# Last batch's tail reworked: residual added on the tensor engine, separate banks for the FFN, and a new placement of the final PV and row-sum matmuls

A Trainium2 kernel in raw Bass, reviewed for correctness before it was run.

## The reference

~~~python
import numpy as np
import jax
import jax.numpy as jnp
def _softmax(x, axis=-1):
    return jax.nn.softmax(x, axis=axis)
def _gelu(x):
    return jax.nn.gelu(x, approximate=True)
def _silu(x):
    return jax.nn.silu(x)
def _sigmoid(x):
    return jax.nn.sigmoid(x)
def _layernorm(x, axis=-1, eps=1e-05):
    m = jnp.mean(x, axis=axis, keepdims=True)
    v = jnp.var(x, axis=axis, keepdims=True)
    return (x - m) / jnp.sqrt(v + eps)
def _scatter_add(tgt, idx, src, axis=0):
    return tgt.at[idx].add(src)
def _segment_sum(src, seg, n):
    return jax.ops.segment_sum(src, seg, n)
kernel_name = 'mk_seq_postln_d1_jaxref_r4_151869'
def setup_inputs(seed: int=0):
    np.random.seed(seed)
    _w = jnp.asarray
    def _L0_attn_setup():
        import jax, jax.numpy as jnp
        import numpy as np
        D = 512
        HQ = 16
        HKV = 4
        HEAD_DIM = D // HQ
        REP = HQ // HKV
        key = jax.random.key(seed)
        kx, kq, kk, kv, ko = jax.random.split(key, 5)
        B, S = (2, 512)
        scale = 1.0 / np.sqrt(D)
        return {'x': jax.random.normal(kx, (B, S, D), dtype=jnp.float32), 'Wq': jax.random.normal(kq, (D, HQ * HEAD_DIM), dtype=jnp.float32) * scale, 'Wk': jax.random.normal(kk, (D, HKV * HEAD_DIM), dtype=jnp.float32) * scale, 'Wv': jax.random.normal(kv, (D, HKV * HEAD_DIM), dtype=jnp.float32) * scale, 'Wo': jax.random.normal(ko, (D, D), dtype=jnp.float32) * scale}
    _L0_attn_in = _L0_attn_setup()
    def _L0_ffn_setup():
        import jax, jax.numpy as jnp
        import numpy as np
        QMAX = 127.0
        QMIN = -128.0
        key = jax.random.key(seed)
        k1, k2, k3 = jax.random.split(key, 3)
        B, N, D, O = (4, 1024, 512, 512)
        x = jax.random.normal(k1, (B, N, D), dtype=jnp.float32)
        weight = jax.random.normal(k2, (O, D), dtype=jnp.float32)
        bias = jax.random.normal(k3, (O,), dtype=jnp.float32)
        return {'x': x, 'weight': weight, 'bias': bias}
    _L0_ffn_in = _L0_ffn_setup()
    _d = {'L0_attn_x': _L0_attn_in['x'], 'L0_attn_Wq': _L0_attn_in['Wq'], 'L0_attn_Wk': _L0_attn_in['Wk'], 'L0_attn_Wv': _L0_attn_in['Wv'], 'L0_attn_Wo': _L0_attn_in['Wo'], 'L0_ffn_weight': _L0_ffn_in['weight'], 'L0_ffn_bias': _L0_ffn_in['bias']}
    _x0 = _d['L0_attn_x']
    _d['L0_attn_x'] = jax.random.normal(jax.random.fold_in(jax.random.key(seed), 1), (8, 512, 512), dtype=_x0.dtype)
    del _x0
    return _d
def reference(L0_attn_x, L0_attn_Wq, L0_attn_Wk, L0_attn_Wv, L0_attn_Wo, L0_ffn_weight, L0_ffn_bias):
    def _L0_attn_ref(x, Wq, Wk, Wv, Wo):
        import jax, jax.numpy as jnp
        import numpy as np
        D = 512
        HQ = 16
        HKV = 4
        HEAD_DIM = D // HQ
        REP = HQ // HKV
        B, S, _ = x.shape
        q = (x @ Wq).reshape(B, S, HQ, HEAD_DIM).transpose(0, 2, 1, 3)
        k = (x @ Wk).reshape(B, S, HKV, HEAD_DIM).transpose(0, 2, 1, 3)
        v = (x @ Wv).reshape(B, S, HKV, HEAD_DIM).transpose(0, 2, 1, 3)
        k = jnp.repeat(k, REP, axis=1)
        v = jnp.repeat(v, REP, axis=1)
        scores = jnp.einsum('bhqd,bhkd->bhqk', q, k) / jnp.sqrt(jnp.asarray(HEAD_DIM, dtype=x.dtype))
        attn = jax.nn.softmax(scores, axis=-1)
        out = jnp.einsum('bhqk,bhkd->bhqd', attn, v)
        out = out.transpose(0, 2, 1, 3).reshape(B, S, HQ * HEAD_DIM)
        return out @ Wo
    def _L0_ffn_ref(x, weight, bias):
        import jax, jax.numpy as jnp
        import numpy as np
        QMAX = 127.0
        QMIN = -128.0
        w_max = jnp.clip(jnp.max(jnp.abs(weight), axis=1, keepdims=True), 1e-08, None)
        w_scale = w_max / QMAX
        w_q = jnp.clip(jnp.round(weight / w_scale), QMIN, QMAX).astype(jnp.int8)
        w_scale = w_scale.squeeze(1).astype(jnp.float32)
        x_max = jnp.max(jnp.abs(x), axis=2, keepdims=True)
        x_scale = jnp.maximum(x_max / QMAX, 1e-12)
        x_q = jnp.clip(jnp.round(x / x_scale), QMIN, QMAX).astype(jnp.int8)
        acc = jnp.einsum('bnd,od->bno', x_q.astype(jnp.int32), w_q.astype(jnp.int32))
        y = acc.astype(jnp.float32) * x_scale.astype(jnp.float32) * w_scale[None, None, :]
        y = y + bias
        return y.astype(x.dtype)
    x = L0_attn_x
    x = _layernorm(x + _L0_attn_ref(x, L0_attn_Wq, L0_attn_Wk, L0_attn_Wv, L0_attn_Wo), axis=-1)
    x = _layernorm(x + _L0_ffn_ref(x, L0_ffn_weight, L0_ffn_bias), axis=-1)
    return x
_drawn_inputs = setup_inputs
def setup_inputs(seed=0):
    import zlib
    import numpy as np
    out = dict(_drawn_inputs(seed))
    spreads = {}
    factors = {}
    for name, (base, spread) in spreads.items():
        noise = np.random.default_rng([zlib.crc32(name.encode()), seed]).standard_normal(out[name].shape)
        drawn = base * np.exp(spread * noise) if base else spread * noise
        out[name] = jnp.asarray(drawn.astype(out[name].dtype))
    for name, factor in factors.items():
        out[name] = (out[name] * factor).astype(out[name].dtype)
    return out
~~~

## The kernel before

This version passed the check below.

Parts that the change does not touch are left out, as marked.

~~~python
from contextlib import ExitStack
import concourse.bass as bass
from concourse import mybir
F32 = mybir.dt.float32
F32R = mybir.dt.float32r
BF16 = mybir.dt.bfloat16
F16 = mybir.dt.float16
ALU = mybir.AluOpType
ACT = mybir.ActivationFunctionType
AX_X = mybir.AxisListType.X
P = 128
HEAD = 32
NKV = 4
LN_EPS = 1e-5
QMAX = 127.0
QMIN = -128.0
ROUND = 12582912.0
HALF_BITS = 0x4200
HALF_AT, HALF_STEP = 3.0, 512.0
K, Q0, V, VT, Q1, Q2, Q3 = 4, 5, 6, 7, 8, 9, 10
FRONT = 11
SPLIT_AT = {0: 0, 1: 1, 2: 2, 3: 3, K: 4, Q0: 5, Q1: 6, Q2: 7, Q3: 8}
SPLITS = 9
Q_JOB = (Q0, Q1, Q2, Q3)
LEAD = 24
RING = 6
FIRST_LEAD = 16
FIRST_Q2_AFTER = (1, 5, 7, 9)
PV_STEPS, PV_LAG = 2, 15
MIDDLE = dict(
# ... lines 31 to 61 left out
FIRST = dict(
# ... lines 63 to 76 left out
LAST = dict(
# ... lines 78 to 110 left out
WO_HI_ACT = (0, 1, 3, 5)
WO_LO_DVE = (0, 5, 7, 8)
WEIGHT_DVE = (3, 21, 34, 39)
WEIGHT_T_PE = (9, 27, 43, 44)
WEIGHT_LOAD_SP = (0, 4, 19, 34)
DIAGONAL_DVE, SPREAD_SCALES = 44, 48
LAST_WO_PE = (45, 57, 59)
LAST_STEPS = dict(res1=0, rstd1=0, norm1=4, maxx=6, round=7, bias=7, xqt=8, xq=9, ffn=10, rescale=12, res2=14,
                  rstd2=15, norm2=15)
LAST_TILE = 2
LAST_TAIL = [(step, t) for _, t, step in sorted((at + t * LAST_TILE, t, step) for t in range(4) for step, at in LAST_STEPS.items())]
def attention_ffn_kernel(nc, x, wq, wk, wv, wo, w_ffn, bias_ffn, out):
    B, S, D = x.shape
    KC = D // P
    QT = S // P
    GROUPS = D // (NKV * HEAD)
    STEPS = GROUPS * QT
    UNITS = STEPS * NKV
    SCALE = float(HEAD) ** -0.5
    STACK = 3 * HEAD
    STACK_M = STACK + 2
    STACKED = 16 * 3 * NKV
    ADDS = NKV * (QT - 1)
    PASSES = 3 * KC
    assert (D, S, GROUPS, QT, KC) == (512, 512, 4, 4, 4) and B % 2 == 0
    with ExitStack() as ctx:
        def sb(name, shape, dt=F32):
            return ctx.enter_context(nc.sbuf_tensor(name, shape, dt))
        def bank(name, n=1):
            return ctx.enter_context(nc.psum_tensor(name, [P, n, 512], F32))
        def sem(name):
            return ctx.enter_context(nc.semaphore(name))
# ... lines 143 to 168 left out
        stack_mark = sb("stack_mark", [P, 3])
        x_scale = sb("x_scale", [P, QT, 3])
        w_stat = x_scale[:].rearrange("p t n -> p (t n)").rearrange("p (n c) -> p n c", c=KC)
        s_bank, st_bank = bank("s_bank", 2), bank("st_bank", 2)
        o_bank, z_bank, front_bank, tail_bank = (bank(n)[:, 0, :] for n in ("o_bank", "z_bank", "front_bank", "tail_bank"))
        y_sb, round_sb, z_sb = (sb(n, [P, D]) for n in ("y_sb", "round_sb", "z_sb"))
        xq_tok = round_sb[:, 0:D // 2].bitcast(BF16)
        xq_sb = sb("xq_sb", [P, KC, P], BF16)
        tail_sets = [dict(y=y_sb[:], xn=x_tok[:, t, :], z=z_sb[:], xq=xq_sb[:], bank=tail_bank) for t in range(QT)]
        last_sets = [dict(y=x_tok[:, t, :], xn=probs[:, 0, t, :], z=probs[:, 1, t, :],
                          xq=probs[:, 3, t, 0:D // 2].bitcast(BF16).rearrange("p (c t) -> p c t", c=KC),
                          bank=(front_bank, s_bank[:, 0, :], s_bank[:, 1, :], tail_bank)[t]) for t in range(QT)]
        first_bank = {0: front_bank, 1: tail_bank, 2: s_bank[:, 0, :], 3: s_bank[:, 1, :], K: st_bank[:, 0, :],
                      Q0: st_bank[:, 1, :], V: o_bank, VT: front_bank, Q1: tail_bank, Q2: o_bank}
        first_parts = {V: probs[:, 2, 0:1, :], Q1: probs[:, 2, 1:3, :], Q2: probs[:, 3, 0:2, :]}
        wq_raw, wkv_raw, wo_raw = probs[:, 0], probs[:, 1], prob_sum[:]
        w_turn = (y_sb[:], round_sb[:])
        consts_set, ident_set = sem("consts_set"), sem("ident_set")
        wq_in, wo_in, bias_in = (sem(n) for n in ("wq_in", "wo_in", "bias_in"))
        wf_in = [sem(f"wf_in{o}") for o in range(KC)]
        wkv_in = (sem("wk_in"), sem("wv_in"))
# ... lines 190 to 213 left out
        out_done, out_stored = sem("out_done"), sem("out_stored")
        def wait(eng, s, value):
            if not (isinstance(value, int) and value <= 0):
                eng.wait_ge(s, value)
# ... lines 218 to 227 left out
        def before(b, p, i):
            return (b, p, i - 1) if i else (b - 1, 1 - p, GROUPS - 1)
        def buffers(b, t):
            return last_sets[t] if isinstance(b, int) and b == B - 1 else tail_sets[t]
        def slot_of(b, i):
            return (b * GROUPS + i) % RING
        def is_last(b):
            return isinstance(b, int) and b == B - 1
        def stack_heads(eng, heads, dst, parts, done):
            for j in heads:
                for r, part in enumerate(parts):
                    eng.dma_start(dst[r * HEAD:(r + 1) * HEAD, j, :].bitcast(F32),
                                  part[j * HEAD:(j + 1) * HEAD, :]).then_inc(done, 16)
        def first_stack_k(eng, j):
            eng.wait_ge(front_lo, SPLIT_AT[K] + 1)
# ... lines 243 to 250 left out
        def _(pe):
            maxes, o_groups = [0], [0, 0]
            tail_uses = dict(wo=0, ffn=0, open=False)
            def share(part, parts):
                return range(PASSES * part // parts, PASSES * (part + 1) // parts)
            def passes(dst, a_hi, a_lo, b_hi, b_lo, numbers):
                for n in numbers:
                    c, m = divmod(n, 3)
                    left, right = ((a_hi, b_hi), (a_hi, b_lo), (a_lo, b_hi))[m]
                    last = nc.tensor.matmul(dst, left(c), right(c), start=(n == 0), stop=(n == PASSES - 1))
                return last
            def front_job(b, f, to, v_parts, numbers=range(PASSES)):
                if f < K:
                    pe.wait_ge(x_tok_in[f], b * 16 + 16)
                    for c in range(KC):
                        last = nc.tensor.transpose(to[:, c * P:(c + 1) * P], x_tok[:, f, c * P:(c + 1) * P], ident[:])
                elif f == VT:
                    for t in range(QT):
                        last = nc.tensor.transpose(to[:, t * P:(t + 1) * P], v_parts[:, 0, t * P:(t + 1) * P], ident[:])
# ... lines 270 to 277 left out
                if numbers.stop == PASSES:
                    last.then_inc(front_done, 1)
            def front_in_turn(b, f, part, parts):
                if part == 0:
                    if f in (VT, Q1):
                        wait(pe, front_hi, b * FRONT + f)
                    else:
                        wait(pe, front_lo, b * SPLITS + (SPLIT_AT[Q0] + 1 if f == V else SPLIT_AT[f]))
                    if isinstance(b, int) and b == 0:
                        pe.wait_ge(wq_lo_done, GROUPS)
                front_job(b, f, front_bank, k_parts, share(part, parts) if f >= K and f != VT else range(PASSES))
            def scores(b, p, i, j, qt):
# ... lines 290 to 292 left out
                elif qt == 0:
                    pe.wait_ge(q_stacked[i], (b + 1) * STACKED)
                    if i == 0 and j == 0:
                        pe.wait_ge(k_stacked, (b + 1) * STACKED)
                wait(pe, max_done, b * UNITS + (i * NKV + j) * QT + qt - 1)
                nc.tensor.matmul(s_bank[:, qt % 2, :], q_stack[0:STACK, i, j, qt * P:(qt + 1) * P],
                                 k_stack[0:STACK, p, j, :], start=True, stop=True).then_inc(s_done, 1)
            def scores_t(b, p, u):
                i, kt, j = u // (QT * NKV), u // NKV % QT, u % NKV
                if kt == 0 and j == 0:
                    pe.wait_ge(m_stacked[i], (b + 1) * 32)
                wait(pe, exp_done, b * UNITS + u - 1)
                nc.tensor.matmul(st_bank[:, j % 2, :], k_stack[0:STACK_M, p, j, kt * P:(kt + 1) * P],
                                 q_stack[0:STACK_M, i, j, :], start=True, stop=True).then_inc(st_done, 1)
            def pv(b, p, s):
                i, kt = divmod(s, QT)
                if s == 0:
                    pe.wait_ge(front_hi, b * FRONT + VT + 1)
                    if isinstance(b, int) and b == 0:
                        pe.wait_ge(front_lo, SPLIT_AT[Q2] + 1)
                if kt == 0:
                    wait(pe, scaled_done, b * GROUPS + i)
                    pe.wait_ge(ml_done, maxes[0])
                    o_groups[0] += 1
                o_groups[1] += 1
                pe.wait_ge(exp_done, b * UNITS + (s + 1) * NKV)
                for j in range(NKV):
                    rows = slice(j * HEAD, (j + 1) * HEAD)
                    last = nc.tensor.matmul(o_bank[rows, :], v_tok[:, p, kt, rows], probs[:, kt, j, :],
                                            start=(kt == 0), stop=(kt == QT - 1), skip_group_check=True)
                last.then_inc(pv_done, 1)
            def sums(b, i):
                wait(pe, o_lo_done, b * GROUPS + i)
                apart = is_last(b) and i == GROUPS - 1
                pe.wait_ge(sum_done, (b * GROUPS + i) * ADDS + ADDS - (2 * NKV if apart else 0))
                addends = (prob_sum[:], probs[:, QT - 2], probs[:, QT - 1]) if apart else (prob_sum[:],)
                for n, addend in enumerate(addends):
                    for j in range(NKV):
                        last = nc.tensor.matmul(z_bank[j * HEAD:(j + 1) * HEAD, :], ones[:, 0:HEAD], addend[:, j, :],
                                                start=(n == 0), stop=(n == len(addends) - 1), skip_group_check=True)
                last.then_inc(z_done, 1)
            def max_t(b, i):
                assert o_groups[1] == o_groups[0] * QT
                wait(pe, scaled_done, o_groups[0])
                if b == 0 and i == 0:
                    pe.wait_ge(front_lo, SPLIT_AT[Q2] + 1)
                pe.wait_ge(max_done, b * UNITS + (i + 1) * QT * NKV)
                nc.tensor.transpose(o_bank[0:NKV * QT, 0:P], row_max[:, i % 2, :], ident[:]).then_inc(mt_done, 1)
                maxes[0] += 1
            def out_proj(b, t, bank, numbers):
                groups = range(numbers.start // 3, (numbers.stop + 2) // 3)
                pe.wait_ge(o_hi_done, b * GROUPS + groups.stop)
                pe.wait_ge(o_lo_done, b * GROUPS + groups.stop)
                tile = slice(t * P, (t + 1) * P)
                last = passes(bank, lambda g: o_hi[:, slot_of(b, g), tile], lambda g: o_lo[:, slot_of(b, g), tile],
                              lambda g: wo_hi[:, g, :], lambda g: wo_lo[:, g, :], numbers)
                if numbers.stop == PASSES:
                    last.then_inc(wo_done, 1)
            def take_tail_bank():
                assert not tail_uses["open"]
                wait(pe, y_done, tail_uses["wo"])
                wait(pe, z2_done, tail_uses["ffn"])
            def out_proj_in_turn(b, t, part, parts):
                if part == 0:
                    assert tail_uses["wo"] == b * QT + t
                    take_tail_bank()
                    tail_uses["wo"] += 1
                out_proj(b, t, tail_bank, share(part, parts))
                tail_uses["open"] = part < parts - 1
            def last_out_proj(t, first, end):
                if first == 0:
                    if t == 0:
                        pe.wait_ge(front_lo, B * SPLITS)
                    elif t < QT - 1:
                        pe.wait_ge(max_done, B * UNITS)
                    else:
                        take_tail_bank()
                out_proj(B - 1, t, last_sets[t]["bank"], range(3 * first, 3 * end))
            def xq_transpose(b, t):
                w = buffers(b, t)
                pe.wait_ge(round_done, b * QT + t + 1)
                low = w["y"].bitcast(F16).rearrange("p (n h) -> p h n", h=2)[:, 0, :]
                for c in range(KC):
                    last = nc.tensor.transpose(w["bank"].bitcast(F16)[:, c * P:(c + 1) * P], low[:, c * P:(c + 1) * P],
                                               ident_half[:])
                last.then_inc(xqt_done, 1)
            def ffn(b, t):
                w = buffers(b, t)
# ... lines 381 to 387 left out
                for c in range(KC):
                    last = nc.tensor.matmul(w["bank"], w["xq"][:, c, :], w_int[:, c, :], start=(c == 0), stop=(c == KC - 1))
                last.then_inc(ffn_done, 1)
            def spread_scales():
                pe.wait_ge(ident_set, 3)
                pe.wait_ge(w_diag_done, KC)
                pe.wait_ge(w_t_read, KC)
                for o in range(KC):
                    last = nc.tensor.matmul(tail_bank[:, o * P:(o + 1) * P], ones[:], y_sb[:, o * P:(o + 1) * P],
                                            start=True, stop=True)
                last.then_inc(w_bcast, 1)
            def weight_transpose(o):
                pe.wait_ge(w_clipped, o + 1)
                wait(pe, w_t_read, o)
                for c in range(KC):
                    last = nc.tensor.transpose(tail_bank[:, c * P:(c + 1) * P], w_turn[o % 2][:, c * P:(c + 1) * P], ident[:])
                last.then_inc(w_t_done, 1)
            def segment(b, p, front, tail):
                plan = plan_of(front, tail)
                for u in range(UNITS):
                    s, j = divmod(u, NKV)
                    scores_t(b, p, u)
                    for lead in leads_of(b, p, u):
                        scores(*lead)
                    for first in range(0, STEPS, PV_STEPS):
                        for n in range(first, first + PV_STEPS):
                            if u == first * NKV + PV_LAG:
                                pv(b, p, n)
                            if u + UNITS == first * NKV + PV_LAG and tail:
                                pv(b - 1, 1 - p, n)
                    if u in plan["sums_pe"]:
                        i = plan["sums_pe"].index(u)
                        if i or tail:
                            gb, _, gi = before(b, p, i)
                            sums(gb, gi)
                    if u in plan["max_pe"]:
# ... lines 424 to 455 left out
            for n in range(FIRST_LEAD):
                scores(0, 0, 0, n // QT, n % QT)
                if n in FIRST_Q2_AFTER:
                    front_job(0, Q2, first_bank[Q2], None, share(FIRST_Q2_AFTER.index(n), len(FIRST_Q2_AFTER)))
            max_t(0, 0)
            segment(0, 0, front=True, tail=False)
            for b in range(1, B - 1):
                segment(b, b % 2, front=True, tail=True)
            segment(B - 1, 1, front=False, tail=True)
            for first in range(0, STEPS, PV_STEPS):
                for n in range(first, first + PV_STEPS):
                    if first * NKV + PV_LAG >= UNITS:
                        pv(B - 1, 1, n)
            sums(B - 1, GROUPS - 1)
            for t in range(QT - 1):
                last_out_proj(t, 2, 3)
            last_out_proj(QT - 1, 0, 3)
            for t in range(QT):
                last_out_proj(t, 3, 4)
            for step, t in LAST_TAIL:
                if step == "xqt":
                    xq_transpose(B - 1, t)
                if step == "ffn":
                    ffn(B - 1, t)
        @block.scalar
        def _(act):
            def front_part(b, p, f, source, parts):
                act.wait_ge(front_done, b * FRONT + f + 1)
                if f < K:
# ... lines 485 to 489 left out
                else:
                    last = nc.scalar.copy(parts[:, 0, :].bitcast(F32R), source)
                last.then_inc(front_hi, 1)
            def front_in_turn(b, p, f):
                if f in Q_JOB:
                    n = Q_JOB.index(f)
                    wait(act, q_stacked[n - 1], (b + (n > 0)) * STACKED)
                if f == K:
                    wait(act, k_stacked, b * STACKED)
                if f == V:
                    act.wait_ge(k_stacked, (b + 1) * STACKED)
# ... lines 501 to 510 left out
            def exp(b, u):
                i, kt, j = u // (QT * NKV), u // NKV % QT, u % NKV
                if j == 0:
                    wait(act, pv_done, b * STEPS + u // NKV - 3)
                    wait(act, sum_done, (b * GROUPS + i - 1) * ADDS + (NKV, NKV, 2 * NKV, 3 * NKV)[kt])
                    if isinstance(b, int) and b == 0 and i == 0:
                        act.wait_ge(*((wq_lo_done, GROUPS), (wkv_lo_done, 2), (q_stacked[1], STACKED),
                                      (q_stacked[2], STACKED))[kt])
                act.wait_ge(st_done, b * UNITS + u + 1)
                nc.scalar.activation(probs[:, kt, j, :], st_bank[:, j % 2, :], ACT.Exp, scale=SCALE).then_inc(exp_done, 1)
            def inverse(b, i):
                wait(act, norm_done, b * GROUPS + i)
                act.wait_ge(z_done, b * GROUPS + i + 1)
                nc.scalar.activation(inv_sum[:], z_bank, ACT.Ln).then_inc(ln_done, 1)
                act.wait_ge(ln_done, b * GROUPS + i + 1)
                nc.scalar.activation(inv_sum[:], inv_sum[:], ACT.Exp, scale=-1.0).then_inc(inv_done, 1)
            def max_hi(b, i):
                wait(act, m_stacked[i - 1], (b + (i > 0)) * 32)
                act.wait_ge(mt_done, b * GROUPS + i + 1)
                nc.scalar.mul(neg_max[:, 0, :].bitcast(F32R), o_bank[0:NKV * QT, 0:P], -1.0).then_inc(mh_done, 1)
            def o_split_hi(b, i):
                n = b * GROUPS + i
                act.wait_ge(norm_done, n + 1)
                if n >= RING:
                    act.wait_ge(wo_done, ((n - RING) // GROUPS + 1) * QT)
                nc.scalar.copy(o_hi[:, slot_of(b, i), :], z_bank).then_inc(o_hi_done, 1)
            def normalize1(b, t):
                w = buffers(b, t)
                act.wait_ge(rs1_done, b * QT + t + 1)
                if not is_last(b):
                    act.wait_ge(front_done, min(b + 2, B - 1) * FRONT + t + 1)
                nc.scalar.activation(w["xn"], w["y"], ACT.Identity, bias=rs1[:, t, 2:3], scale=rs1[:, t, 1:2]).then_inc(xn_done, 1)
            def round_x(b, t):
                w, n = buffers(b, t), b * QT + t
                act.wait_ge(xinv_done, n + 1)
                if n == 0:
                    act.wait_ge(w_t_done, KC)
                wait(act, xq_turned, min(n, (B - 1) * QT) * 16)
                to, bias = (w["y"], ROUND + HALF_BITS) if is_last(b) else (round_sb[:], ROUND)
                nc.scalar.activation(to, w["xn"], ACT.Copy, bias=bias, scale=x_scale[:, t, 2:3]).then_inc(round_done, 1)
            def unround_x(b, t):
                n = b * QT + t
                act.wait_ge(round_done, n + 1)
                nc.scalar.activation(xq_tok, round_sb[:], ACT.Copy, bias=-ROUND).then_inc(unround_done, 1)
            def xq_evacuate(b, t):
                w = buffers(b, t)
                act.wait_ge(xqt_done, t + 1)
                nc.scalar.activation(w["xq"], w["bank"].bitcast(F16)[:, 0:D].rearrange("p (c t) -> p c t", c=KC), ACT.Copy,
                                     bias=-HALF_AT * HALF_STEP, scale=HALF_STEP).then_inc(xqt_read, 1)
            def normalize2(b, t):
                w = buffers(b, t)
                act.wait_ge(rs2_done, b * QT + t + 1)
                nc.scalar.activation(w["z"], w["z"], ACT.Identity, bias=rs2[:, t, 2:3], scale=rs2[:, t, 1:2]).then_inc(out_done, 1)
            def segment(b, p, front, tail):
                plan = plan_of(front, tail)
                for u in range(UNITS):
# ... lines 567 to 584 left out
                    for t in range(QT):
# ... lines 586 to 593 left out
                        if not tail and u == WEIGHT_T_PE[t] + 1:
                            act.wait_ge(w_t_done, t + 1)
                            nc.scalar.activation(w_int[:, :, t * P:(t + 1) * P], tail_bank.rearrange("p (c o) -> p c o", c=KC), ACT.Copy,
                                                 bias=-ROUND).then_inc(w_t_read, 1)
                        if not tail and u == WO_HI_ACT[t]:
                            act.wait_ge(wo_in, 16 * NKV)
                            nc.scalar.copy(wo_hi[:, t, :], wo_raw[:, t, :]).then_inc(wo_hi_done, 1)
                    if not tail and u == SPREAD_SCALES + 1:
                        act.wait_ge(w_bcast, 1)
                        nc.scalar.copy(w_scale[:], tail_bank).then_inc(w_t_read, 1)
            nc.scalar.preload_act_table_set("natural_log_exp_and_others")
            first_front(0)
# ... lines 606 to 618 left out
            first_front(Q1)
            first_front(Q2)
            max_hi(0, 0)
            segment(0, 0, front=True, tail=False)
            for b in range(1, B - 1):
                segment(b, b % 2, front=True, tail=True)
            segment(B - 1, 1, front=False, tail=True)
            inverse(B - 1, GROUPS - 1)
            o_split_hi(B - 1, GROUPS - 1)
            for step, t in LAST_TAIL:
                if step == "norm1":
                    normalize1(B - 1, t)
                if step == "round":
                    round_x(B - 1, t)
                if step == "xq":
                    xq_evacuate(B - 1, t)
                if step == "norm2":
                    normalize2(B - 1, t)
        @block.vector
        def _(dve):
            def front_part(b, f, source, parts):
# ... lines 640 to 644 left out
                else:
                    last = nc.vector.tensor_tensor(parts[:, 1, :].bitcast(F32R), source, parts[:, 0, :], ALU.subtract)
                last.then_inc(front_lo, 1)
            def first_front(f):
                front_part(0, f, first_bank[f], first_parts.get(f, k_parts if f == K else q_parts))
# ... lines 650 to 659 left out
            def row_maxima(b, p, i, j, qt):
                if j == 0 and qt == 0:
                    wait(dve, mt_done, b * GROUPS + i - 1)
                dve.wait_ge(s_done, b * UNITS + (i * NKV + j) * QT + qt + 1)
                nc.vector.tensor_reduce(row_max[:, i % 2, j * QT + qt:j * QT + qt + 1], s_bank[:, qt % 2, :],
                                        AX_X, ALU.max).then_inc(max_done, 1)
# ... lines 666 to 670 left out
            def correct(b, i):
                dve.wait_ge(inv_done, b * GROUPS + i + 1)
                wait(dve, norm_done, b * GROUPS + i)
                nc.vector.scalar_tensor_tensor(out=z_bank, in0=z_bank, scalar=-1.0, in1=inv_sum[:], op0=ALU.mult,
                                               op1=ALU.mult).then_inc(correct_done, 1)
            def scale_o(b, i):
                dve.wait_ge(pv_done, b * STEPS + (i + 1) * QT)
                dve.wait_ge(inv_done, b * GROUPS + i + 1)
                dve.wait_ge(correct_done, b * GROUPS + i + 1)
                nc.vector.tensor_tensor(inv_sum[:], o_bank, inv_sum[:], ALU.mult).then_inc(scaled_done, 1)
            def normalize(b, i):
                dve.wait_ge(scaled_done, b * GROUPS + i + 1)
                nc.vector.scalar_tensor_tensor(out=z_bank, in0=z_bank, scalar=2.0, in1=inv_sum[:], op0=ALU.add,
                                               op1=ALU.mult).then_inc(norm_done, 1)
            def o_split_lo(b, i):
                n = b * GROUPS + i
                dve.wait_ge(o_hi_done, n + 1)
                nc.vector.tensor_tensor(o_lo[:, slot_of(b, i), :], z_bank, o_hi[:, slot_of(b, i), :].bitcast(F32),
                                        ALU.subtract).then_inc(o_lo_done, 1)
            def residual1(b, t):
                w, n = buffers(b, t), b * QT + t
                if is_last(b):
                    dve.wait_ge(x_tok_in[t], B * 16 + 16)
                else:
                    dve.wait_ge(x_res_in, n * 16 + 16)
                wait(dve, wo_done, n + 1)
                nc.vector.tensor_tensor(w["y"], w["bank"], w["y"], ALU.add).then_inc(y_done, 1)
            def statistics(t, source, mv, done):
                nc.vector.bn_stats(stats[:, t, :], source)
                dve.drain()
                nc.vector.bn_aggr(mv[:, t, :], stats[:, t, :]).then_inc(done, 1)
            def statistics1(b, t):
                dve.wait_ge(y_done, b * QT + t + 1)
                statistics(t, buffers(b, t)["y"], mv1, mv1_done)
            def scale_of_x(b, t):
                n = b * QT + t
                dve.wait_ge(xn_done, n + 1)
                nc.vector.tensor_reduce(x_scale[:, t, 0:1], buffers(b, t)["xn"], AX_X, ALU.max,
                                        apply_absolute_value=True).then_inc(xmax_done, 1)
                dve.wait_ge(xmax_done, n + 1)
                nc.vector.tensor_scalar(x_scale[:, t, 1:2], x_scale[:, t, 0:1], 1.0 / QMAX, 1e-12, ALU.mult,
                                        ALU.max).then_inc(xsc_done, 1)
                dve.wait_ge(xsc_done, n + 1)
# ... lines 714 to 719 left out
            def residual2(b, t):
# ... lines 721 to 723 left out
                if not is_last(b):
                    wait(dve, out_stored, n * 16)
                nc.vector.tensor_tensor(w["z"], w["bank"], w["xn"], ALU.add).then_inc(z2_done, 1)
            def statistics2(b, t):
                dve.wait_ge(z2_done, b * QT + t + 1)
                statistics(t, buffers(b, t)["z"], mv2, mv2_done)
            def prepare_weight(o):
                raw = w_turn[o % 2]
                dve.wait_ge(wf_in[o], 16)
                nc.vector.tensor_reduce(w_stat[:, 0, o:o + 1], raw, AX_X, ALU.max,
                                        apply_absolute_value=True).then_inc(w_max_done, 1)
                dve.wait_ge(w_max_done, o + 1)
                nc.vector.tensor_scalar(w_stat[:, 1, o:o + 1], w_stat[:, 0, o:o + 1], 1e-8, 1.0 / QMAX, ALU.max,
# ... lines 737 to 791 left out
            for n, value in enumerate((-0.5, LN_EPS, -1.0)):
                last = nc.vector.memset(small[:, n:n + 1], value)
            last.then_inc(consts_set, 1)
            nc.vector.memset(ones[:], 1.0).then_inc(consts_set, 1)
            nc.vector.memset(k_stack[STACK:P, :, :, :].bitcast(F32), 1.0).then_inc(consts_set, 1)
            first_front(0)
# ... lines 798 to 813 left out
            max_lo(0, 0)
            segment(0, 0, front=True, tail=False)
            for b in range(1, B - 1):
                segment(b, b % 2, front=True, tail=True)
            segment(B - 1, 1, front=False, tail=True)
            correct(B - 1, GROUPS - 1)
            scale_o(B - 1, GROUPS - 1)
            normalize(B - 1, GROUPS - 1)
            o_split_lo(B - 1, GROUPS - 1)
            for step, t in LAST_TAIL:
                if step == "res1":
                    residual1(B - 1, t)
                    statistics1(B - 1, t)
                if step == "maxx":
                    scale_of_x(B - 1, t)
                if step == "rescale":
                    rescale(B - 1, t)
                if step == "res2":
                    residual2(B - 1, t)
                    statistics2(B - 1, t)
        @block.gpsimd
        def _(pool):
            def add_probs(b, s, j):
                i, kt = divmod(s, QT)
                if kt == 1:
                    if b == 0 and i == 0:
                        pool.wait_ge(wo_lo_done, GROUPS)
                    wait(pool, z_done, b * GROUPS + i)
                    first = probs[:, 0, j, :]
                else:
                    pool.wait_ge(sum_done, (b * GROUPS + i) * ADDS + (kt - 2) * NKV + j + 1)
                    first = prob_sum[:, j, :]
                pool.wait_ge(exp_done, b * UNITS + s * NKV + j + 1)
                nc.gpsimd.tensor_tensor(prob_sum[:, j, :], first, probs[:, kt, j, :], ALU.add).then_inc(sum_done, 1)
            def inv_std(n, t, mv, mv_done, rs, done):
                pool.wait_ge(mv_done, n + 1)
# ... lines 850 to 855 left out
            def add_bias(b, t):
# ... lines 857 to 859 left out
                pool.wait_ge(round_done, n + 1)
                nc.gpsimd.tensor_tensor(xn, xn, bias[:], ALU.add).then_inc(xb_done, 1)
            def segment(b, front, tail):
                plan = plan_of(front, tail)
                for u in range(UNITS):
# ... lines 865 to 873 left out
                    if ps % QT > 0 and (s > 0 or tail) and (front or s == 0 or ps < STEPS - 2):
                        add_probs(pb, ps, j)
            nc.gpsimd.memset(ident[:], 0.0).then_inc(ident_set, 1)
            pool.wait_ge(ident_set, 1)
            nc.gpsimd.affine_select(out=ident[:], in_=ident[:], compare_op=ALU.not_equal, fill=1.0, base=0,
                                    pattern=[[-1, P]], channel_multiplier=1).then_inc(ident_set, 1)
            pool.wait_ge(ident_set, 2)
            nc.gpsimd.tensor_copy(ident_half[:], ident[:]).then_inc(ident_set, 1)
            pool.wait_ge(consts_set, 3)
            for j in range(NKV):
# ... lines 884 to 891 left out
            pool.wait_ge(m_stacked[0], 32)
            pool.dma_start(bias[:], bias_ffn.rearrange("(a n) -> a n", a=1).to_broadcast([P, D])).then_inc(bias_in, 16)
            for j in range(NKV):
                pool.wait_ge(first_k_stacked[j], STACKED // NKV)
                pool.wait_ge(first_q_stacked[j], STACKED // NKV)
            nc.gpsimd.memset(stack_mark[:, 0:1], 0.0).then_inc(k_stacked, STACKED)
            nc.gpsimd.memset(stack_mark[:, 1:2], 0.0).then_inc(q_stacked[0], STACKED)
            pool.wait_ge(first_q2_stacked, STACKED)
            nc.gpsimd.memset(stack_mark[:, 2:3], 0.0).then_inc(q_stacked[2], STACKED)
            segment(0, front=True, tail=False)
            for b in range(1, B - 1):
                segment(b, front=True, tail=True)
            segment(B - 1, front=False, tail=True)
            for step, t in LAST_TAIL:
                n = (B - 1) * QT + t
                if step == "rstd1":
                    inv_std(n, t, mv1, mv1_done, rs1, rs1_done)
                if step == "bias":
                    add_bias(B - 1, t)
                if step == "rstd2":
                    inv_std(n, t, mv2, mv2_done, rs2, rs2_done)
        @block.sync
        def _(sp):
            def load_x(b, t):
                wait(sp, front_done, (b - 1) * FRONT + t + 1)
                wait(sp, z2_done, (b - 3) * QT + t + 1)
                sp.dma_start(x_tok[:, t, :], x[b, t * P:(t + 1) * P, :]).then_inc(x_tok_in[t], 16)
            def stack_front(b, p, f, parts):
                sp.wait_ge(front_lo, b * SPLITS + SPLIT_AT[f] + 1)
# ... lines 921 to 930 left out
            def load_residual(b, t):
                if b == 0 and t == 0:
                    sp.wait_ge(w_bcast, 1)
                wait(sp, xn_done, b * QT + t)
                sp.dma_start(y_sb[:], x[b, t * P:(t + 1) * P, :]).then_inc(x_res_in, 16)
            def store(b, t):
                wait(sp, out_done, b * QT + t + 1)
                sp.dma_start(out[b, t * P:(t + 1) * P, :], buffers(b, t)["z"]).then_inc(out_stored, 16)
            def turn_xq(b, t):
                n = b * QT + t
                sp.wait_ge(unround_done, n + 1)
                wait(sp, ffn_done, n)
                sp.dma_start_transpose(xq_sb[:], xq_tok).then_inc(xq_turned, 16)
            def load_weight(o):
                wait(sp, w_t_done, o - 1)
                sp.dma_start(w_turn[o % 2], w_ffn[o * P:(o + 1) * P, :]).then_inc(wf_in[o], 16)
            def segment(b, p, front, tail):
                plan = plan_of(front, tail)
                for u in range(UNITS):
# ... lines 950 to 952 left out
                    for t in range(QT):
                        if u == plan["load_x_sp"][t]:
                            if front:
                                load_x(b + 1, t)
                            else:
                                sp.wait_ge(z2_done, (b - 1) * QT + t + 1)
                                sp.dma_start(x_tok[:, t, :], x[b, t * P:(t + 1) * P, :]).then_inc(x_tok_in[t], 16)
                        if tail and u == plan["turn_sp"][t]:
                            turn_xq(b - 1, t)
# ... lines 962 to 994 left out
_INS = ["L0_attn_x", "L0_attn_Wq", "L0_attn_Wk", "L0_attn_Wv", "L0_attn_Wo", "L0_ffn_weight", "L0_ffn_bias"]
def kernel(**inputs):
# ... lines 997 to 1002 left out
    for name in _INS:
        a = _np.ascontiguousarray(inputs[name])
        arrays[f"in_{name}"] = a
        args.append(nc.dram_tensor(f"in_{name}", a.shape, _mybir.dt.from_np(a.dtype), kind="ExternalInput").ap())
    shape = tuple(inputs["L0_attn_x"].shape)
    args.append(nc.dram_tensor("out_0", shape, _mybir.dt.float32, kind="ExternalOutput").ap())
# ... lines 1009 to 1012 left out
~~~

## The change

The change shortens the serial tail after the last batch's attention. The first residual is added on the tensor engine by an identity matmul into the output-projection bank, so the layernorm statistics and normalisation read PSUM directly and a vector pass disappears. The FFN of the last batch moves to the banks that scores, PV and sums have finished with. The last group's PV steps are issued earlier inside the segment, and its row sums are split so that the reciprocal can start before the final PV step.

~~~diff
--- before.py
+++ after.py
@@ -117,9 +117,11 @@
 LAST_WO_PE = (45, 57, 59)
 LAST_STEPS = dict(res1=0, rstd1=0, norm1=4, maxx=6, round=7, bias=7, xqt=8, xq=9, ffn=10, rescale=12, res2=14,
                   rstd2=15, norm2=15)
 LAST_TILE = 2
-LAST_TAIL = [(step, t) for _, t, step in sorted((at + t * LAST_TILE, t, step) for t in range(4) for step, at in LAST_STEPS.items())]
+LAST_PV = {12: 58, 14: 62}
+def last_tail():
+    return [(step, t) for _, t, step in sorted((at + t * LAST_TILE, t, step) for t in range(4) for step, at in LAST_STEPS.items())]
 def attention_ffn_kernel(nc, x, wq, wk, wv, wo, w_ffn, bias_ffn, out):
     B, S, D = x.shape
     KC = D // P
     QT = S // P
@@ -174,11 +176,12 @@
         y_sb, round_sb, z_sb = (sb(n, [P, D]) for n in ("y_sb", "round_sb", "z_sb"))
         xq_tok = round_sb[:, 0:D // 2].bitcast(BF16)
         xq_sb = sb("xq_sb", [P, KC, P], BF16)
         tail_sets = [dict(y=y_sb[:], xn=x_tok[:, t, :], z=z_sb[:], xq=xq_sb[:], bank=tail_bank) for t in range(QT)]
-        last_sets = [dict(y=x_tok[:, t, :], xn=probs[:, 0, t, :], z=probs[:, 1, t, :],
+        last_sets = [dict(sum=(front_bank, s_bank[:, 0, :], s_bank[:, 1, :], tail_bank)[t], y=x_tok[:, t, :],
+                          xn=probs[:, 0, t, :], z=probs[:, 1, t, :],
                           xq=probs[:, 3, t, 0:D // 2].bitcast(BF16).rearrange("p (c t) -> p c t", c=KC),
-                          bank=(front_bank, s_bank[:, 0, :], s_bank[:, 1, :], tail_bank)[t]) for t in range(QT)]
+                          bank=(st_bank[:, 0, :], st_bank[:, 1, :], o_bank, z_bank)[t]) for t in range(QT)]
         first_bank = {0: front_bank, 1: tail_bank, 2: s_bank[:, 0, :], 3: s_bank[:, 1, :], K: st_bank[:, 0, :],
                       Q0: st_bank[:, 1, :], V: o_bank, VT: front_bank, Q1: tail_bank, Q2: o_bank}
         first_parts = {V: probs[:, 2, 0:1, :], Q1: probs[:, 2, 1:3, :], Q2: probs[:, 3, 0:2, :]}
         wq_raw, wkv_raw, wo_raw = probs[:, 0], probs[:, 1], prob_sum[:]
@@ -256,9 +259,9 @@
             def passes(dst, a_hi, a_lo, b_hi, b_lo, numbers):
                 for n in numbers:
                     c, m = divmod(n, 3)
                     left, right = ((a_hi, b_hi), (a_hi, b_lo), (a_lo, b_hi))[m]
-                    last = nc.tensor.matmul(dst, left(c), right(c), start=(n == 0), stop=(n == PASSES - 1))
+                    last = nc.tensor.matmul(dst, left(c), right(c), start=(n == 0), stop=(n == PASSES - 1), skip_group_check=True)
                 return last
             def front_job(b, f, to, v_parts, numbers=range(PASSES)):
                 if f < K:
                     pe.wait_ge(x_tok_in[f], b * 16 + 16)
@@ -305,8 +308,9 @@
                 nc.tensor.matmul(st_bank[:, j % 2, :], k_stack[0:STACK_M, p, j, kt * P:(kt + 1) * P],
                                  q_stack[0:STACK_M, i, j, :], start=True, stop=True).then_inc(st_done, 1)
             def pv(b, p, s):
                 i, kt = divmod(s, QT)
+                assert o_groups[1] == o_groups[0] * QT or kt
                 if s == 0:
                     pe.wait_ge(front_hi, b * FRONT + VT + 1)
                     if isinstance(b, int) and b == 0:
                         pe.wait_ge(front_lo, SPLIT_AT[Q2] + 1)
@@ -320,17 +324,27 @@
                     rows = slice(j * HEAD, (j + 1) * HEAD)
                     last = nc.tensor.matmul(o_bank[rows, :], v_tok[:, p, kt, rows], probs[:, kt, j, :],
                                             start=(kt == 0), stop=(kt == QT - 1), skip_group_check=True)
                 last.then_inc(pv_done, 1)
+            def last_sums(part):
+                i = GROUPS - 1
+                if part == 0:
+                    wait(pe, o_lo_done, (B - 1) * GROUPS + i)
+                    pe.wait_ge(sum_done, ((B - 1) * GROUPS + i) * ADDS + ADDS - 2 * NKV)
+                pe.wait_ge(exp_done, B * UNITS - (NKV if part < 2 else 0))
+                for n in ((0, 1) if part == 0 else (2,)):
+                    addend = (prob_sum[:], probs[:, QT - 2], probs[:, QT - 1])[n]
+                    for j in range(NKV):
+                        last = nc.tensor.matmul(z_bank[j * HEAD:(j + 1) * HEAD, :], ones[:, 0:HEAD], addend[:, j, :],
+                                                start=(n == 0), stop=(n == 2), skip_group_check=True)
+                if part:
+                    last.then_inc(z_done, 1)
             def sums(b, i):
                 wait(pe, o_lo_done, b * GROUPS + i)
-                apart = is_last(b) and i == GROUPS - 1
-                pe.wait_ge(sum_done, (b * GROUPS + i) * ADDS + ADDS - (2 * NKV if apart else 0))
-                addends = (prob_sum[:], probs[:, QT - 2], probs[:, QT - 1]) if apart else (prob_sum[:],)
-                for n, addend in enumerate(addends):
-                    for j in range(NKV):
-                        last = nc.tensor.matmul(z_bank[j * HEAD:(j + 1) * HEAD, :], ones[:, 0:HEAD], addend[:, j, :],
-                                                start=(n == 0), stop=(n == len(addends) - 1), skip_group_check=True)
+                pe.wait_ge(sum_done, (b * GROUPS + i + 1) * ADDS)
+                for j in range(NKV):
+                    last = nc.tensor.matmul(z_bank[j * HEAD:(j + 1) * HEAD, :], ones[:, 0:HEAD], prob_sum[:, j, :],
+                                            start=True, stop=True, skip_group_check=True)
                 last.then_inc(z_done, 1)
             def max_t(b, i):
                 assert o_groups[1] == o_groups[0] * QT
                 wait(pe, scaled_done, o_groups[0])
@@ -346,8 +360,11 @@
                 tile = slice(t * P, (t + 1) * P)
                 last = passes(bank, lambda g: o_hi[:, slot_of(b, g), tile], lambda g: o_lo[:, slot_of(b, g), tile],
                               lambda g: wo_hi[:, g, :], lambda g: wo_lo[:, g, :], numbers)
                 if numbers.stop == PASSES:
+                    if is_last(b):
+                        pe.wait_ge(x_tok_in[t], B * 16 + 16)
+                        last = nc.tensor.matmul(bank, ident[:], x_tok[:, t, :], start=False, stop=True, skip_group_check=True)
                     last.then_inc(wo_done, 1)
             def take_tail_bank():
                 assert not tail_uses["open"]
                 wait(pe, y_done, tail_uses["wo"])
@@ -366,9 +383,9 @@
                     elif t < QT - 1:
                         pe.wait_ge(max_done, B * UNITS)
                     else:
                         take_tail_bank()
-                out_proj(B - 1, t, last_sets[t]["bank"], range(3 * first, 3 * end))
+                out_proj(B - 1, t, last_sets[t]["sum"], range(3 * first, 3 * end))
             def xq_transpose(b, t):
                 w = buffers(b, t)
                 pe.wait_ge(round_done, b * QT + t + 1)
                 low = w["y"].bitcast(F16).rearrange("p (n h) -> p h n", h=2)[:, 0, :]
@@ -410,9 +427,9 @@
                     for lead in leads_of(b, p, u):
                         scores(*lead)
                     for first in range(0, STEPS, PV_STEPS):
                         for n in range(first, first + PV_STEPS):
-                            if u == first * NKV + PV_LAG:
+                            if u == (LAST_PV.get(n, UNITS) if is_last(b) and n >= 12 else first * NKV + PV_LAG):
                                 pv(b, p, n)
                             if u + UNITS == first * NKV + PV_LAG and tail:
                                 pv(b - 1, 1 - p, n)
                     if u in plan["sums_pe"]:
@@ -461,19 +478,17 @@
             segment(0, 0, front=True, tail=False)
             for b in range(1, B - 1):
                 segment(b, b % 2, front=True, tail=True)
             segment(B - 1, 1, front=False, tail=True)
-            for first in range(0, STEPS, PV_STEPS):
-                for n in range(first, first + PV_STEPS):
-                    if first * NKV + PV_LAG >= UNITS:
-                        pv(B - 1, 1, n)
-            sums(B - 1, GROUPS - 1)
+            last_sums(0)
+            last_sums(1)
+            pv(B - 1, 1, STEPS - 1)
             for t in range(QT - 1):
                 last_out_proj(t, 2, 3)
             last_out_proj(QT - 1, 0, 3)
             for t in range(QT):
                 last_out_proj(t, 3, 4)
-            for step, t in LAST_TAIL:
+            for step, t in last_tail():
                 if step == "xqt":
                     xq_transpose(B - 1, t)
                 if step == "ffn":
                     ffn(B - 1, t)
@@ -538,9 +553,9 @@
                 w = buffers(b, t)
                 act.wait_ge(rs1_done, b * QT + t + 1)
                 if not is_last(b):
                     act.wait_ge(front_done, min(b + 2, B - 1) * FRONT + t + 1)
-                nc.scalar.activation(w["xn"], w["y"], ACT.Identity, bias=rs1[:, t, 2:3], scale=rs1[:, t, 1:2]).then_inc(xn_done, 1)
+                nc.scalar.activation(w["xn"], w["sum"] if is_last(b) else w["y"], ACT.Identity, bias=rs1[:, t, 2:3], scale=rs1[:, t, 1:2]).then_inc(xn_done, 1)
             def round_x(b, t):
                 w, n = buffers(b, t), b * QT + t
                 act.wait_ge(xinv_done, n + 1)
                 if n == 0:
@@ -624,9 +639,9 @@
                 segment(b, b % 2, front=True, tail=True)
             segment(B - 1, 1, front=False, tail=True)
             inverse(B - 1, GROUPS - 1)
             o_split_hi(B - 1, GROUPS - 1)
-            for step, t in LAST_TAIL:
+            for step, t in last_tail():
                 if step == "norm1":
                     normalize1(B - 1, t)
                 if step == "round":
                     round_x(B - 1, t)
@@ -688,21 +703,21 @@
                 nc.vector.tensor_tensor(o_lo[:, slot_of(b, i), :], z_bank, o_hi[:, slot_of(b, i), :].bitcast(F32),
                                         ALU.subtract).then_inc(o_lo_done, 1)
             def residual1(b, t):
                 w, n = buffers(b, t), b * QT + t
-                if is_last(b):
-                    dve.wait_ge(x_tok_in[t], B * 16 + 16)
-                else:
-                    dve.wait_ge(x_res_in, n * 16 + 16)
+                dve.wait_ge(x_res_in, n * 16 + 16)
                 wait(dve, wo_done, n + 1)
                 nc.vector.tensor_tensor(w["y"], w["bank"], w["y"], ALU.add).then_inc(y_done, 1)
             def statistics(t, source, mv, done):
                 nc.vector.bn_stats(stats[:, t, :], source)
                 dve.drain()
                 nc.vector.bn_aggr(mv[:, t, :], stats[:, t, :]).then_inc(done, 1)
             def statistics1(b, t):
-                dve.wait_ge(y_done, b * QT + t + 1)
-                statistics(t, buffers(b, t)["y"], mv1, mv1_done)
+                if is_last(b):
+                    dve.wait_ge(wo_done, b * QT + t + 1)
+                else:
+                    dve.wait_ge(y_done, b * QT + t + 1)
+                statistics(t, buffers(b, t)["sum" if is_last(b) else "y"], mv1, mv1_done)
             def scale_of_x(b, t):
                 n = b * QT + t
                 dve.wait_ge(xn_done, n + 1)
                 nc.vector.tensor_reduce(x_scale[:, t, 0:1], buffers(b, t)["xn"], AX_X, ALU.max,
@@ -819,11 +834,10 @@
             correct(B - 1, GROUPS - 1)
             scale_o(B - 1, GROUPS - 1)
             normalize(B - 1, GROUPS - 1)
             o_split_lo(B - 1, GROUPS - 1)
-            for step, t in LAST_TAIL:
+            for step, t in last_tail():
                 if step == "res1":
-                    residual1(B - 1, t)
                     statistics1(B - 1, t)
                 if step == "maxx":
                     scale_of_x(B - 1, t)
                 if step == "rescale":
@@ -901,9 +915,9 @@
             segment(0, front=True, tail=False)
             for b in range(1, B - 1):
                 segment(b, front=True, tail=True)
             segment(B - 1, front=False, tail=True)
-            for step, t in LAST_TAIL:
+            for step, t in last_tail():
                 n = (B - 1) * QT + t
                 if step == "rstd1":
                     inv_std(n, t, mv1, mv1_done, rs1, rs1_done)
                 if step == "bias":
~~~

## The check

The check is the build for the chip, then a run in the instruction-level simulator with its race detector on. The run must end, and the outputs must be finite and agree with the reference within bounds. The ways it can end:

A. it passes
B. a data race: two accesses to the same memory (SBUF, PSUM or DRAM) that nothing orders, a PSUM bank conflict among them
C. a semaphore race: a wait that different increments can meet, or an increment or clear that is not ordered with a wait and can change what the wait sees
D. deadlock or hang: instructions wait on each other for ever, whether the build finds the cycle, the simulator stops, or the run times out
E. NaN or inf turns up in an output or on the way
F. wrong values: finite, but they differ from the reference by more than the check allows
G. a read of memory that was never written or still holds another tile's data, or an access out of bounds
H. the build refuses the kernel: no space, an operand or instruction that the hardware rules do not allow, or a check of the builder such as low-precision accumulation
I. the chip stops the program with an error

## The review, before the run

Numbers used: B = 8, STEPS = 16, UNITS = 64, NKV = 4, QT = 4, GROUPS = 4.

**PV steps of the last batch (least trusted).** The old code issued steps 12 and 13 at u = 63 (12·4 + 15). It issued 14 and 15 in a loop after the segment.

The new test is `u == (LAST_PV.get(n, UNITS) if is_last(b) and n >= 12 else ...)` with `LAST_PV = {12: 58, 14: 62}`, looked up by `n`, not by `first`:
- n = 12 is issued at u = 58.
- n = 13 gets UNITS = 64, and `for u in range(UNITS)` stops at 63.
- n = 14 is issued at u = 62.
- n = 15 gets 64, but is issued afterwards by `pv(B - 1, 1, STEPS - 1)`.

Nothing shown issues step 13. The clause `u + UNITS == first * NKV + PV_LAG` serves only batch b-1, and no segment follows the last. Each `pv` increments `pv_done` once, so the total is 7·16 + 15 = 127.

`scale_o(B - 1, 3)` waits for `b * STEPS + (i + 1) * QT` = 128. The vector engine stops there, so `scaled_done`, `norm_done`, `o_hi_done` and `o_lo_done` of group 3 never come. ACT stops in `o_split_hi`, and PE stops in `last_out_proj(t, 3, 4)`.

The new assert in `pv` fires only at kt = 0, so it accepts a final group of three steps. Without the wait, the missing kt = 1 term would give wrong values.

**`last_sums` and `exp_done`.** `last_sums(1)` reads `probs[:, QT - 1]`, written by exps 60 to 63. Its wait is `B * UNITS - (NKV if part < 2 else 0)`; parts are only 0 and 1, so it always waits for 508, never 512.

`scores_t(63)` has waited for 7·64 + 62 = 510, which covers heads 0 and 1. Heads 2 and 3 are not covered by `exp_done`; `pv(15)` waits for 512 only afterwards.

An indirect order may exist. `last_sums(0)` waits on group 2's `o_lo_done`, which follows ACT's `o_split_hi(2)`. If the left-out plan puts that after exp 63, the read is ordered; otherwise it is a data race that PE reaches before the stall. In time, the eight matmuls of part 0 probably hide it.

**pv(12) at u = 58.** It waits for group 2's `scaled_done`. `pv(11)` is at u = 55 and `scores_t(58)` is already issued, so this works only if group 2's sums sit before 58 and its inverse at or before 58. The plan is not shown.

**Residual on PE.** `x_tok_in[t]` reaches 8·16 + 16 with the second load, matching the wait. The identity matmul uses start=False into the same bank after pass 11. By the Trainium skill's PSUM page, it therefore adds where the group has written. `wo_done` moves to this matmul.

**y_done.** The last batch no longer increments it. `take_tail_bank` needs 28, and batches 0 to 6 give 28. Safe in the lines shown.

**Sum banks.** Front, two score banks and tail keep their old guards (`front_lo`, `max_done`, `take_tail_bank`). `statistics1` waits on `wo_done`. `normalize1` follows through `rs1_done`.

**FFN banks.** st, o and z banks are rewritten only after `round_done`. That follows the exps, `scale_o` and both splits through ACT and DVE order. Safe.

**x_tok reuse.** `round_x` overwrites it after the `wo_done` → statistics → `rs1_done` → `xn_done` → `xinv_done` chain. Safe.

**Ordinary sums.** `(b * GROUPS + i + 1) * ADDS` equals the old count. For the last group, +4 matches the adds Pool still performs.

**Numerics and shapes.** Identity times x in fp32 is harmless. Outputs are 512 fp32, one bank each. `skip_group_check` covers groups split over time.

The missing increment is certain from the lines shown. The only real question is whether the detector stops the run at `probs[:, 3]` first.

A 2%, B 31%, C 1%, D 61%, E 1%, F 1%, G 1%, H 2%, I 0%.

Forecast: D

## The result

The version deadlocked.

~~~text
DeadlockException: Deadlock detected!
simulate(): machine quiescent with 7 timeline(s) still parked — deadlock:
  core 0 I-11243: parked on SemWait { wait: SyncWait { sync_type: semaphore, id: 170, ant_name: Some("mv1_done"), wait_mode: sem_ge_imm, wait_value: Some(29), wait_reg: None }, receive_overhead_ns: 35 }
  core 0 I-11244: parked on DeviceAcquire { device: Engine { engine: Pool, component: WAIT_STAGE }, role: OTHER, parts: DeviceParts { mask: 65535, mode: 0 } }
  core 0 I-11245: parked on DeviceAcquire { device: Engine { engine: Pool, component: WAIT_STAGE }, role: OTHER, parts: DeviceParts { mask: 65535, mode: 0 } }
  core 0 I-12199: parked on SemWait { wait: SyncWait { sync_type: semaphore, id: 187, ant_name: Some("out_done"), wait_mode: sem_ge_imm, wait_value: Some(29), wait_reg: None }, receive_overhead_ns: 0 }
  core 0 I-4953: parked on SemWait { wait: SyncWait { sync_type: semaphore, id: 165, ant_name: Some("o_hi_done"), wait_mode: sem_ge_imm, wait_value: Some(32), wait_reg: None }, receive_overhead_ns: 12 }
  core 0 I-7170: parked on SemWait { wait: SyncWait { sync_type: semaphore, id: 164, ant_name: Some("norm_done"), wait_mode: sem_ge_imm, wait_value: Some(32), wait_reg: None }, receive_overhead_ns: 4 }
  core 0 I-9530: parked on SemWait { wait: SyncWait { sync_type: semaphore, id: 157, ant_name: Some("pv_done"), wait_mode: sem_ge_imm, wait_value: Some(128), wait_reg: None }, receive_overhead_ns: 11 }
  Core 0: DVE is stuck at I-9530 (EventSemaphore, just before kernel.py:695): pv_done (Sem157) is 127 and must be >= 128. Everything found on this core that adds to it has run; PE I-4923 (Matmult, kernel.py:325) is the last in program order.
  Core 0: SP is stuck at I-12199 (DMACopy, kernel.py:952): out_done (Sem187) is 28 and must be >= 29. ACT I-7199 (Activation, kernel.py:578) would add 1, but comes 17 instructions after I-7170, where ACT is stuck; 3 more instructions would add to it.
  Core 0: PL is stuck at I-11243 (TensorTensor, kernel.py:864): mv1_done (Sem170) is 28 and must be >= 29. DVE I-9539 (BNStatsAggregate, kernel.py:713) would add 1, but comes 6 instructions after I-9530, where DVE is stuck; 3 more instructions would add to it.
  Core 0: PE is stuck at I-4953 (EventSemaphore, just before kernel.py:263): o_hi_done (Sem165) is 31 and must be >= 32. ACT I-7171 (TensorCopy, kernel.py:551) would add 1, but comes 1 instruction after I-7170, where ACT is stuck.
[cut]
~~~

## The repair

A later version passed the same check. Against the failing version:

~~~diff
--- before.py
+++ after.py
@@ -112,19 +112,19 @@
 WO_LO_DVE = (0, 5, 7, 8)
 WEIGHT_DVE = (3, 21, 34, 39)
 WEIGHT_T_PE = (9, 27, 43, 44)
 WEIGHT_LOAD_SP = (0, 4, 19, 34)
 DIAGONAL_DVE, SPREAD_SCALES = 44, 48
 LAST_WO_PE = (45, 57, 59)
 LAST_STEPS = dict(res1=0, rstd1=0, norm1=4, maxx=6, round=7, bias=7, xqt=8, xq=9, ffn=10, rescale=12, res2=14,
                   rstd2=15, norm2=15)
 LAST_TILE = 2
-LAST_PV = {12: 58, 14: 62}
+LAST_PV = {12: 58, 13: 58, 14: 62}
 def last_tail():
     return [(step, t) for _, t, step in sorted((at + t * LAST_TILE, t, step) for t in range(4) for step, at in LAST_STEPS.items())]
 def attention_ffn_kernel(nc, x, wq, wk, wv, wo, w_ffn, bias_ffn, out):
     B, S, D = x.shape
     KC = D // P
     QT = S // P
     GROUPS = D // (NKV * HEAD)
     STEPS = GROUPS * QT
     UNITS = STEPS * NKV
~~~

## Why

**Cause.** Two lines together drop one PV step of the last batch:

- `LAST_PV = {12: 58, 14: 62}`
- `if u == (LAST_PV.get(n, UNITS) if is_last(b) and n >= 12 else first * NKV + PV_LAG):`

The lookup uses the single step `n`. A step without a key gets `UNITS`, which is 64, and the loop `for u in range(UNITS)` ends at 63. Step 12 is issued at u = 58 and step 14 at u = 62. Steps 13 and 15 are never issued inside the segment. Step 15 has its own call afterwards, `pv(B - 1, 1, STEPS - 1)`. Step 13 has none.

The old code issued 12 and 13 together at u = 12·4 + 15 = 63, and 14 and 15 in a loop after the segment. The change deleted that loop.

**Arithmetic.** Each `pv` ends in `last.then_inc(pv_done, 1)`. Batches 0 to 6 give 7·16 = 112 and the last gives 15, which makes 127. `scale_o(B - 1, GROUPS - 1)` waits for `b * STEPS + (i + 1) * QT`, which is 7·16 + 16 = 128. The tool states the same: `pv_done (Sem157) is 127 and must be >= 128`, and "Everything found on this core that adds to it has run".

**Who waits for whom.** The root is an increment that does not exist, not a circle of waits.

- PE in code order: `last_sums(0)`, `last_sums(1)`, `pv` of step 15, the earlier `last_out_proj` calls, then `last_out_proj(t, 3, 4)`. It has finished every `pv`, so nothing ahead of it can raise `pv_done`.
- DVE in code order: `correct`, `scale_o`, `normalize`, `o_split_lo`, then the tail. It stops in `scale_o`, before `normalize` adds to `norm_done`.
- ACT has passed `inverse`. It stops in `o_split_hi`, waiting for `norm_done` 32 from that later DVE step.
- PE then stops at `o_hi_done` 32, which ACT's copy one instruction later would add.
- Pool waits for `mv1_done` 29 from DVE's tail, and SP waits for `out_done` 29 from ACT's tail. The two `DeviceAcquire` entries are on Pool's wait stage.

**Repair.** The only changed line is `LAST_PV = {12: 58, 13: 58, 14: 62}`. Step 13 now follows step 12 at u = 58. It waits for `exp_done` 448 + 56 = 504, and `scores_t(58)` has already waited for 448 + 57 = 505, so it does not stall there. The count becomes 128. This is a cure: the kt = 1 product of the last group is computed again. Lowering the wait to 127 would only silence the stall and leave that product out of the sum (not run).

Looking the table up by `first` would not do either (not run). Step 15 would then come at u = 62 and wait for `exp_done` 512, but the exp that reaches 512 needs `scores_t(63)`, which is later in PE's order.

**Not the cause.** The identity matmul for the residual, the new `sum` and `bank` entries, the split `last_sums` and the function `last_tail()` are the same in the passing version. The new assert in `pv` tests only at kt = 0, so it lets a final group of three steps through.

**Not settled.** `last_sums(1)` waits for 508, because `part < 2` is always true. The repaired version passed with that wait in place, but the lines shown do not say which order, if any, covers heads 2 and 3 of the last exps.

## On a chip

It would hang on a chip too: by the code, no instruction makes the 128th increment of `pv_done`, whatever the timing. The Trainium skill's page on debugging hangs lists an unsatisfiable semaphore wait among the kernel-level causes, and such an execute ends in the runtime's timeout. No chip run is shown.

## The review in hindsight

The review was right. The deciding step was to evaluate the new placement test for each of n = 12, 13, 14 and 15, and to look for a call that covers the keys falling through to `UNITS`: "Nothing shown issues step 13." It then summed the increments to 127 against a wait for 128. That is the tool's line, and the stops it named for DVE, ACT and PE match the report.

One point stayed open: the 31% given to a data race, chiefly on `probs[:, 3]`. The reading of the `exp_done` wait as 508 is correct. Whether another order covers heads 2 and 3 was left to plan lines that are not shown, with a guess about timing added ("probably hide it"). The run shows PE past that read, since it is parked at the wait just before a later projection matmul. The printed report names no race, although it is cut. The later version passed with the same wait.

## What to carry to other kernels

When a schedule moves from a formula to a table with a default, evaluate it for every index, and check that each index falling to the default is issued exactly once somewhere else. Here the default lay just past the loop's end, so a missing key dropped a step without any complaint from the build. After such a move, add up the increments over the whole program and compare the sum with the largest wait. An assert that tests at the start of each group does not check that the last group is complete.
